# A change to a kernel

A Trainium2 kernel in Tile for eight cores. Each change is traced through the code before it is run; then its result is given, and at the end why.

## The reference

~~~python
import numpy as np
import jax
import jax.numpy as jnp
def _softmax(x, axis=-1):
    return jax.nn.softmax(x, axis=axis)
def _gelu(x):
    return jax.nn.gelu(x, approximate=True)
def _silu(x):
    return jax.nn.silu(x)
def _sigmoid(x):
    return jax.nn.sigmoid(x)
def _layernorm(x, axis=-1, eps=1e-05):
    m = jnp.mean(x, axis=axis, keepdims=True)
    v = jnp.var(x, axis=axis, keepdims=True)
    return (x - m) / jnp.sqrt(v + eps)
def _scatter_add(tgt, idx, src, axis=0):
    return tgt.at[idx].add(src)
def _segment_sum(src, seg, n):
    return jax.ops.segment_sum(src, seg, n)
kernel_name = 'mk_seq_preln_d1_jaxref_r8_d3fe8d'
def setup_float32(seed: int=0):
    np.random.seed(seed)
    _w = jnp.asarray
    def _L0_attn_setup():
        import jax, jax.numpy as jnp
        import numpy as np
        H = 8
        LN_EPS = 1e-05
        key = jax.random.key(0)
        ks = jax.random.split(key, 4)
        B, S, D = (4, 256, 128)
        x = jax.random.normal(ks[0], (B, S, D), dtype=jnp.float32)
        sc = 1.0 / np.sqrt(D)
        Wq = jax.random.normal(ks[1], (D, D), dtype=jnp.float32) * sc
        Wk = jax.random.normal(ks[2], (D, D), dtype=jnp.float32) * sc
        Wv = jax.random.normal(ks[3], (D, D * H), dtype=jnp.float32) * sc
        return {'x': x, 'Wq': Wq, 'bq': jnp.zeros((D,), jnp.float32), 'Wk': Wk, 'bk': jnp.zeros((D,), jnp.float32), 'Wv': Wv, 'bv': jnp.zeros((D * H,), jnp.float32), 'gamma': jnp.ones((D,), jnp.float32), 'beta': jnp.zeros((D,), jnp.float32)}
    _L0_attn_in = _L0_attn_setup()
    def _L0_ffn_setup():
        import jax, jax.numpy as jnp
        import numpy as np
        NUM_EXPERTS = 8
        TOP_K = 2
        D_MODEL = 128
        D_HID = 512
        BATCH, SEQ = (2, 256)
        key = jax.random.key(0)
        ks = jax.random.split(key, 5)
        s = 0.02
        return {'x': jax.random.normal(ks[0], (BATCH, SEQ, D_MODEL), dtype=jnp.float32), 'Wg': jax.random.normal(ks[1], (D_MODEL, NUM_EXPERTS), dtype=jnp.float32) * s, 'bg': jnp.zeros((NUM_EXPERTS,), dtype=jnp.float32), 'W0': jax.random.normal(ks[2], (NUM_EXPERTS, D_MODEL, D_HID), dtype=jnp.float32) * s, 'b0': jnp.zeros((NUM_EXPERTS, D_HID), dtype=jnp.float32), 'W1': jax.random.normal(ks[3], (NUM_EXPERTS, D_MODEL, D_HID), dtype=jnp.float32) * s, 'b1': jnp.zeros((NUM_EXPERTS, D_HID), dtype=jnp.float32), 'W2': jax.random.normal(ks[4], (NUM_EXPERTS, D_HID, D_MODEL), dtype=jnp.float32) * s, 'b2': jnp.zeros((NUM_EXPERTS, D_MODEL), dtype=jnp.float32)}
    _L0_ffn_in = _L0_ffn_setup()
    _d = {'L0_attn_x': _L0_attn_in['x'], 'L0_attn_Wq': _L0_attn_in['Wq'], 'L0_attn_bq': _L0_attn_in['bq'], 'L0_attn_Wk': _L0_attn_in['Wk'], 'L0_attn_bk': _L0_attn_in['bk'], 'L0_attn_Wv': _L0_attn_in['Wv'], 'L0_attn_bv': _L0_attn_in['bv'], 'L0_attn_gamma': _L0_attn_in['gamma'], 'L0_attn_beta': _L0_attn_in['beta'], 'L0_ffn_Wg': _L0_ffn_in['Wg'], 'L0_ffn_bg': _L0_ffn_in['bg'], 'L0_ffn_W0': _L0_ffn_in['W0'], 'L0_ffn_b0': _L0_ffn_in['b0'], 'L0_ffn_W1': _L0_ffn_in['W1'], 'L0_ffn_b1': _L0_ffn_in['b1'], 'L0_ffn_W2': _L0_ffn_in['W2'], 'L0_ffn_b2': _L0_ffn_in['b2']}
    _x0 = _d['L0_attn_x']
    _d['L0_attn_x'] = jax.random.normal(jax.random.fold_in(jax.random.key(0), 1), (2, 2048, 128), dtype=_x0.dtype)
    del _x0
    return _d
def reference_float32(L0_attn_x, L0_attn_Wq, L0_attn_bq, L0_attn_Wk, L0_attn_bk, L0_attn_Wv, L0_attn_bv, L0_attn_gamma, L0_attn_beta, L0_ffn_Wg, L0_ffn_bg, L0_ffn_W0, L0_ffn_b0, L0_ffn_W1, L0_ffn_b1, L0_ffn_W2, L0_ffn_b2):
    def _L0_attn_ref(x, Wq, bq, Wk, bk, Wv, bv, gamma, beta):
        import jax, jax.numpy as jnp
        import numpy as np
        H = 8
        LN_EPS = 1e-05
        B, S, D = x.shape
        dk = D // H
        mu = jnp.mean(x, axis=-1, keepdims=True)
        var = jnp.mean(jnp.square(x - mu), axis=-1, keepdims=True)
        xn = (x - mu) * jax.lax.rsqrt(var + LN_EPS) * gamma + beta
        q = (xn @ Wq + bq).reshape(B, S, H, dk).transpose(0, 2, 1, 3)
        k = (xn @ Wk + bk).reshape(B, S, H, dk).transpose(0, 2, 1, 3)
        v = (xn @ Wv + bv).reshape(B, S, H, D).transpose(0, 2, 1, 3)
        scores = jnp.einsum('bhsd,bhtd->bhst', q, k) / jnp.sqrt(jnp.asarray(dk, x.dtype))
        p = jax.nn.softmax(scores, axis=-1)
        att = jnp.einsum('bhst,bhtd->bhsd', p, v)
        out = att.reshape(S, B, D, H).sum(axis=-1).reshape(B, S, D)
        return out
    def _L0_ffn_ref(x, Wg, bg, W0, b0, W1, b1, W2, b2):
        import jax, jax.numpy as jnp
        import numpy as np
        NUM_EXPERTS = 8
        TOP_K = 2
        D_MODEL = 128
        D_HID = 512
        BATCH, SEQ = (2, 256)
        n, s, d = x.shape
        gate_logits = x @ Wg + bg
        top_vals, top_idx = jax.lax.top_k(gate_logits, TOP_K)
        w = jax.nn.softmax(top_vals, axis=-1)
        combine = jnp.sum(jax.nn.one_hot(top_idx, NUM_EXPERTS, dtype=x.dtype) * w[..., None], axis=-2)
        xf = x.reshape(n * s, d)
        h = jnp.einsum('td,edh->eth', xf, W0) + b0[:, None, :]
        g = jax.nn.silu(jnp.einsum('td,edh->eth', xf, W1) + b1[:, None, :])
        y = jnp.einsum('eth,ehd->etd', h * g, W2) + b2[:, None, :]
        out = jnp.einsum('te,etd->td', combine.reshape(n * s, NUM_EXPERTS), y)
        return out.reshape(n, s, d)
    x = L0_attn_x
    x = x + _L0_attn_ref(_layernorm(x, axis=-1), L0_attn_Wq, L0_attn_bq, L0_attn_Wk, L0_attn_bk, L0_attn_Wv, L0_attn_bv, L0_attn_gamma, L0_attn_beta)
    x = x + _L0_ffn_ref(_layernorm(x, axis=-1), L0_ffn_Wg, L0_ffn_bg, L0_ffn_W0, L0_ffn_b0, L0_ffn_W1, L0_ffn_b1, L0_ffn_W2, L0_ffn_b2)
    return x
_drawn_inputs = setup_float32
def setup_float32(seed=0):
    import zlib
    import numpy as np
    out = dict(_drawn_inputs(seed))
    spreads = {'L0_attn_bq': (0.0, 0.1),
     'L0_attn_bk': (0.0, 2.0),
     'L0_attn_bv': (0.0, 0.1),
     'L0_attn_gamma': (1.0, 0.2),
     'L0_attn_beta': (0.0, 0.1),
     'L0_ffn_bg': (0.0, 0.1),
     'L0_ffn_b0': (0.0, 0.8),
     'L0_ffn_b1': (0.0, 0.8),
     'L0_ffn_b2': (0.0, 0.493)}
    factors = {'L0_ffn_W0': 6.904, 'L0_ffn_W1': 6.964, 'L0_ffn_W2': 6.312}
    for name, (base, spread) in spreads.items():
        noise = np.random.default_rng([zlib.crc32(name.encode()), seed]).standard_normal(out[name].shape)
        drawn = base * np.exp(spread * noise) if base else spread * noise
        out[name] = jnp.asarray(drawn.astype(out[name].dtype))
    for name, factor in factors.items():
        out[name] = (out[name] * factor).astype(out[name].dtype)
    return out
def setup_inputs():
    return {k: jnp.asarray(v).astype(jnp.bfloat16) for k, v in setup_float32(0).items()}
def reference(**inputs):
    out = reference_float32(**{k: v.astype(jnp.float32) for k, v in inputs.items()})
    return jax.tree.map(lambda v: v.astype(jnp.bfloat16), out)
~~~

## The kernel

This version passes the check below.

~~~python
import numpy as np
import concourse.bass as bass
import concourse.tile as tile
from concourse import mybir
from concourse.masks import make_identity
F32 = mybir.dt.float32
BF16 = mybir.dt.bfloat16
F16 = mybir.dt.float16
U32 = mybir.dt.uint32
AF = mybir.ActivationFunctionType
OP = mybir.AluOpType
AX = mybir.AxisListType
EPS = 1e-5
SHIFT = 7.0
def input_shard_spec():
    hp = ("core_b", "hbm")
    return {
        "L0_attn_x": ("core_a", None, None),
        "L0_attn_Wq": (None, hp),
        "L0_attn_bq": (hp,),
        "L0_attn_Wk": (None, hp),
        "L0_attn_bk": (hp,),
        "L0_attn_Wv": (None, hp),
        "L0_attn_bv": (hp,),
    }
def kernel(tc, ins, outs):
    nc = tc.nc
    x = ins["L0_attn_x"]
    out = outs[0]
    pe, dve, act, pool, sp = nc.tensor, nc.vector, nc.scalar, nc.gpsimd, nc.sync
    import contextlib
    with contextlib.ExitStack() as st:
        cst = st.enter_context(tc.sbuf_pool(name="cst", bufs=1))
        wrk = st.enter_context(tc.sbuf_pool(name="wrk", bufs=2))
        slw = st.enter_context(tc.sbuf_pool(name="slw", bufs=1))
        ppool = st.enter_context(tc.sbuf_pool(name="pp", bufs=8))
        psS = st.enter_context(tc.psum_pool(name="psS", bufs=2))
        psP = st.enter_context(tc.psum_pool(name="psP", bufs=1))
        xt = cst.tile([128, 16, 128], BF16, name="xt")
        xsrc = x[0].rearrange("(p n) d -> p n d", n=16)
        wk = cst.tile([128, 32], BF16, name="wk")
        wq = cst.tile([128, 32], BF16, name="wq")
        wv = cst.tile([128, 256], BF16, name="wv")
        gba = cst.tile([128, 1], BF16, name="gba")
        gbb = cst.tile([128, 1], BF16, name="gbb")
        bqr = cst.tile([1, 32], BF16, name="bqr")
        bvr = cst.tile([8, 32], BF16, name="bvr")
        xr = cst.tile([128, 2, 2, 128], BF16, name="xr")
        sp.dma_start(out=xt[:, 0:4, :], in_=xsrc[:, 0:4, :])
        sp.dma_start(out=gba[:], in_=ins["L0_attn_gamma"][:].rearrange("(p o) -> p o", o=1))
        sp.dma_start(out=wk[:], in_=ins["L0_attn_Wk"][:, :])
        sp.dma_start(out=wq[:], in_=ins["L0_attn_Wq"][:, :])
        sp.dma_start(out=xt[:, 4:8, :], in_=xsrc[:, 4:8, :])
        sp.dma_start(out=gbb[:], in_=ins["L0_attn_beta"][:].rearrange("(p o) -> p o", o=1))
        sp.dma_start(out=bqr[:], in_=ins["L0_attn_bq"][:].rearrange("(o c) -> o c", o=1))
        sp.dma_start(out=wv[:], in_=ins["L0_attn_Wv"][:, :])
        sp.dma_start(out=xt[:, 8:12, :], in_=xsrc[:, 8:12, :])
        sp.dma_start(out=xt[:, 12:16, :], in_=xsrc[:, 12:16, :])
        sp.dma_start(out=bvr[:], in_=ins["L0_attn_bv"][:].rearrange("(c k) -> k c", k=8))
        pid = sp.partition_id()
        xrows = x[0][bass.ds((pid % 4) * 512, 512), :]
        w1s = cst.tile([128, 8, 512], BF16, name="w1s")
        w0s = cst.tile([128, 8, 512], BF16, name="w0s")
        w2s = cst.tile([128, 8, 4, 128], BF16, name="w2s")
        w1b = cst.tile([128, 8, 512], BF16, name="w1b")
        w0b = cst.tile([128, 8, 512], BF16, name="w0b")
        W0, W1, W2 = ins["L0_ffn_W0"], ins["L0_ffn_W1"], ins["L0_ffn_W2"]
        wg = cst.tile([128, 8], BF16, name="wg")
        wgb = cst.tile([128, 8], BF16, name="wgb")
        b2 = cst.tile([8, 128], BF16, name="b2")
        for k in range(2):
            es = slice(4 * k, 4 * k + 4)
            for ws, wb, W in ((w1s, w1b, W1), (w0s, w0b, W0)):
                sp.dma_start(out=ws[0:127, es], in_=W[es, 0:127, :].rearrange("e d h -> d e h"))
                sp.dma_start(out=wb[0:127, es], in_=W[es, 127:128, :].rearrange("e o h -> o e h").broadcast_to([127, 4, 512]))
            if k == 0:
                sp.dma_start(out=w1s[127:128, :, :], in_=ins["L0_ffn_b1"][:, :].unsqueeze(0))
                sp.dma_start(out=w0s[127:128, :, :], in_=ins["L0_ffn_b0"][:, :].unsqueeze(0))
                sp.dma_start(out=xr[:], in_=xrows.rearrange("(h p u) d -> p h u d", h=2, u=2))
                sp.dma_start(out=wg[0:127], in_=ins["L0_ffn_Wg"][0:127, :])
                dve.memset(wgb[:], 0.0)
                sp.dma_start(out=wgb[0:127], in_=ins["L0_ffn_Wg"][127:128, :].broadcast_to([127, 8]))
                sp.dma_start(out=wg[127:128], in_=ins["L0_ffn_bg"][:].unsqueeze(0))
                sp.dma_start(out=b2[:], in_=ins["L0_ffn_b2"][:, :])
        for k in range(2):
            es = slice(4 * k, 4 * k + 4)
            sp.dma_start(out=w2s[:, es], in_=W2[es, :, :].rearrange("e (j p) d -> p e j d", p=128))
        scr = cst.tile([128, 1], F32, name="scr")
        zz = cst.tile([128, 512], BF16, name="zz")
        idb = cst.tile([128, 128], BF16, name="idb")
        idf = cst.tile([128, 128], F32, name="idf")
        amat = cst.tile([128, 128], F32, name="amat")
        gw = cst.tile([128, 128], F32, name="gw")
        wvf = cst.tile([128, 32], F32, name="wvf")
        gv = cst.tile([128, 32], F32, name="gv")
        ones1 = cst.tile([8, 128], BF16, name="ones1")
        oneb = cst.tile([1, 1], BF16, name="oneb")
        mhalf = cst.tile([128, 8], F32, name="mhalf")
        ebase = cst.tile([128, 1], F32, name="ebase")
        mone = cst.tile([128, 1], F32, name="mone")
        vall = cst.tile([128, 16, 2, 17], F16, name="vall")
        sgn = cst.tile([128, 2], F32, name="sgn")
        iota = cst.tile([128, 8], F32, name="iota")
        res012 = cst.tile([128, 3, 128], BF16, name="res012")
        res3 = cst.tile([128, 128], BF16, name="res3")
        res = [res012[:, 0], res012[:, 1], res012[:, 2], res3[:]]
        okt = [cst.tile([128, 8], BF16, name=f"okt{k}") for k in range(2)]
        gd1 = cst.tile([128, 8], BF16, name="gd1")
        gd2 = cst.tile([128, 8], BF16, name="gd2")
        onec = cst.tile([128, 1], BF16, name="onec")
        idh = cst.tile([128, 128], F16, name="idh")
        kT = cst.tile([128, 2048], BF16, name="kT")
        qT = [cst.tile([128, 2048], BF16, name=f"qT{h}") for h in range(2)]
        xff = [cst.tile([128, 128], F32, name=f"xff{u}") for u in range(4)]
        ET = mybir.EngineType
        st.enter_context(tc.manual_schedule(engines={ET.PE, ET.Activation, ET.DVE, ET.Pool, ET.SP}))
        dve.memset(idb[:], 0.0)
        pool.affine_select(out=idb[:], in_=idb[:], compare_op=OP.not_equal, fill=1.0, base=0, pattern=[[-1, 128]], channel_multiplier=1)
        dve.memset(scr[:], 1.0)
        act.activation(scr[:], scr[:], AF.Exp)
        dve.memset(zz[:], 0.0)
        def warm(n, tag):
            wm = psP.tile([128, 512], F32, name="wm", tag=tag)
            for _ in range(n):
                pe.matmul(wm[:], zz[:, 0:128], zz[:], start=True, stop=True)
        warm(2, "y")
        warm(2, "h")
        dve.memset(gw[:, 32:96], 0.0)
        dve.tensor_copy(idf[:], idb[:])
        dve.tensor_scalar(amat[:], idf[:], 1.0 / 128.0, None, OP.subtract)
        KPAD = float(np.array([0x3F803F80], dtype=np.uint32).view(np.float32)[0])
        assert -4.0 * SHIFT / 32.0 == -0.875
        QPAD = float(np.array([0xBF60BF60], dtype=np.uint32).view(np.float32)[0])
        def pad(t, c0, c1, v):
            pool.memset(t[96:128, c0 * 512 : c1 * 512].bitcast(F32), v)
        pad(kT, 0, 1, KPAD)
        pad(qT[0], 0, 1, QPAD)
        pool.memset(oneb[:], 1.0)
        pool.memset(mhalf[:], -0.5)
        pool.memset(vall[:], 1.0)
        pool.memset(mone[:], -1.0)
        pool.memset(ones1[:], 1.0)
        pool.memset(ebase[:], 2.718281828459045)
        pad(qT[0], 1, 2, QPAD)
        pad(kT, 1, 4, KPAD)
        for e in range(8):
            pool.memset(iota[:, e : e + 1], float(e))
        for k in range(2):
            pool.memset(sgn[:, k : k + 1], k - 0.5)
        for u in range(4):
            pool.memset(xff[u][:, 127:128], 1.0)
        for u in range(2):
            pool.memset(okt[u][:], 1.0)
        pool.memset(onec[:], 1.0)
        pool.tensor_copy(idh[:], idb[:])
        gbf = cst.tile([128, 2], F32, name="gbf")
        wh = cst.tile([128, 3, 96], BF16, name="wh")
        wvh = cst.tile([128, 32], BF16, name="wvh")
        wvl = cst.tile([128, 32], BF16, name="wvl")
        wr3 = cst.tile([128, 2, 96], BF16, name="wr3")
        bq3 = cst.tile([1, 2, 96], BF16, name="bq3")
        wl = cst.tile([128, 3, 96], BF16, name="wl")
        qb = cst.tile([128, 2], F32, name="qb")
        bvb = cst.tile([128, 32], F32, name="bvb")
        xrb = cst.tile([128, 2, 2, 128], F32, name="xrb")
        xT = cst.tile([128, 2048], BF16, name="xT")
        Rb = cst.tile([96, 2048], F32, name="Rb")
        stt_ = cst.tile([128, 16, 6], F32, name="bnst")
        mv = cst.tile([128, 16, 2], F32, name="mv")
        vv = cst.tile([128, 16], F32, name="vv")
        rr = cst.tile([128, 16], F32, name="rr")
        wps = {}
        def prep_w1():
            dve.tensor_copy(gbf[:, 0:1], gba[:])
            dve.tensor_scalar(gw[:, 0:32], wk[:], gbf[:, 0:1], None, OP.mult)
            dve.tensor_scalar(gw[:, 32:128].rearrange("p (h c) -> p h c", c=48)[:, :, 0:16], wq[:].rearrange("p (h c) -> p h c", h=2), gbf[:, 0:1], None, OP.mult)
            wps["k"] = psP.tile([128, 128], F32, name="wps", tag="pv")
            pe.matmul(wps["k"][:, 0:96], amat[:], gw[:, 0:96], start=True, stop=True)
            rep = wps["k"][:, 0:96].rearrange("p (a c) -> p a c", a=3).unsqueeze(2).broadcast_to([128, 3, 3, 32])
            act.copy(wh[:].rearrange("p a (r c) -> p a r c", r=3), rep)
        def prep_w2():
            rep = wps["k"][:, 0:96].rearrange("p (a c) -> p a c", a=3).unsqueeze(2).broadcast_to([128, 3, 3, 32])
            dve.tensor_tensor(wl[:].rearrange("p a (r c) -> p a r c", r=3), rep, wh[:].rearrange("p a (r c) -> p a r c", r=3), OP.subtract)
        def prep_qb():
            pool.memset(wr3[:], 0.0)
            pool.memset(bq3[:], 0.0)
            for h in range(2):
                hs = slice(h * 16, h * 16 + 16)
                pool.tensor_copy(wr3[:, h].rearrange("p (r c) -> p r c", r=3)[:, :, hs], wq[:, hs].unsqueeze(1).broadcast_to([128, 3, 16]))
                pool.tensor_copy(bq3[:, h].rearrange("p (r c) -> p r c", r=3)[:, :, hs], bqr[:, hs].unsqueeze(1).broadcast_to([1, 3, 16]))
        def qb_mm():
            t = psP.tile([128, 2], F32, name="qbp", tag="pv")
            wps["q"] = t
            for h in range(2):
                pe.matmul(t[0:96, h : h + 1], wr3[:, h, :], gbb[:],
                          start=(h == 0), stop=False, skip_group_check=True)
                pe.matmul(t[0:96, h : h + 1], bq3[:, h, :], oneb[:],
                          start=False, stop=(h == 1), skip_group_check=True)
        def prep_qb2():
            dve.tensor_copy(qb[0:96, :], wps["q"][0:96, :])
        def prep_v():
            dve.tensor_copy(gbf[:, 1:2], gbb[:])
            dve.tensor_reduce(wvf[:], wv[:].rearrange("p (c k) -> p c k", k=8), AX.X, OP.add)
            dve.tensor_scalar(gv[:], wvf[:], gbf[:, 0:1], None, OP.mult)
            t = psP.tile([128, 32], F32, name="wvp", tag="pv")
            wps["v"] = t
            pe.matmul(t[:], amat[:], gv[:], start=True, stop=True)
        def prep_v2():
            t = wps["v"]
            dve.tensor_copy(wvh[:], t[:])
            dve.tensor_tensor(wvl[:], t[:], wvh[:], OP.subtract)
        def prep_bv2():
            t = psP.tile([128, 32], F32, name="bvp", tag="g")
            wps["b"] = t
            pe.matmul(t[:], gbf[:, 1:2].broadcast_to([128, 128]), wvf[:], start=True, stop=False)
            pe.matmul(t[:], ones1[:], bvr[:], start=False, stop=True)
        def prep_bv4():
            dve.tensor_copy(bvb[:], wps["b"][:])
        def prep_bv3():
            for h in range(2):
                pool.tensor_tensor(
                    xrb[:, h].rearrange("p u (a b) -> p (u a) b", b=16), xr[:, h].rearrange("p u (a b) -> p (u a) b", b=16),
                    bvb[:, h * 16 : h * 16 + 16].unsqueeze(1).broadcast_to([128, 16, 16]), OP.add)
        def stats(c, now=True):
            ns = range(4 * c, 4 * c + 4)
            cs = slice(4 * c, 4 * c + 4)
            for n in ns:
                dve.bn_stats(stt_[:, n, :], xt[:, n, :])
            for n in ns:
                dve.bn_aggr(mv[:, n, :], stt_[:, n, :])
            dve.tensor_scalar(vv[:, cs], mv[:, cs, 1], 1.0 + EPS, EPS * EPS, OP.mult, OP.add)
            if now:
                rpow(c)
        def stats_a(c):
            for n in range(4 * c, 4 * c + 4):
                dve.bn_stats(stt_[:, n, :], xt[:, n, :])
        def stats_b(c):
            cs = slice(4 * c, 4 * c + 4)
            for n in range(4 * c, 4 * c + 4):
                dve.bn_aggr(mv[:, n, :], stt_[:, n, :])
            dve.tensor_scalar(vv[:, cs], mv[:, cs, 1], 1.0 + EPS, EPS * EPS, OP.mult, OP.add)
        def rpow(c):
            cs = slice(4 * c, 4 * c + 4)
            pool.tensor_tensor(rr[:, cs], vv[:, cs], mhalf[:, 0:4], OP.pow)
        PT = {}
        def trans(c, eng, tag):
            th = psP.tile([128, 512], BF16, name="th", tag=tag)
            for k in range(4):
                pe.transpose(th[:, k * 128 : k * 128 + 128], xt[:, 4 * c + k, :], idb[:])
            eng(xT[:, c * 512 : c * 512 + 512], th[:])
        def rbc_mm(c, tag="h"):
            rp = psP.tile([128, 512], F32, name="rp", tag=tag)
            PT[("r", c)] = rp
            for k in range(4):
                n = 4 * c + k
                pe.transpose(rp[0:96, k * 128 : k * 128 + 128], rr[:, n : n + 1].broadcast_to([128, 96]), idf[:])
        def rbc_ev(c, eng):
            eng(Rb[:, c * 512 : c * 512 + 512], PT.pop(("r", c))[0:96, :])
        def rbc(c, eng):
            rbc_mm(c)
            rbc_ev(c, eng)
        def proj_mm(j, c, ps):
            sl = slice(c * 512, c * 512 + 512)
            pe.matmul(ps[0:96, :], wh[:, j, :], xT[:, sl], start=True, stop=False)
            pe.matmul(ps[0:96, :], wl[:, j, :], xT[:, sl], start=False, stop=True)
        def proj_tmp(c, ps):
            tmp = wrk.tile([96, 512], F32, name="ptmp", tag="ptmp", bufs=3)
            dve.tensor_tensor(tmp[:], ps[0:96, :], Rb[:, c * 512 : c * 512 + 512], OP.mult)
            return tmp
        def proj_hi(j, c, tmp, eng):
            sl = slice(c * 512, c * 512 + 512)
            if j == 0:
                (act.copy if eng is act else eng.tensor_copy)(kT[0:96, sl], tmp[:])
            elif eng is act:
                act.activation(qT[j - 1][0:96, sl], tmp[:], AF.Identity, bias=qb[0:96, j - 1 : j])
            else:
                eng.tensor_scalar(qT[j - 1][0:96, sl], tmp[:], qb[0:96, j - 1 : j], None, OP.add)
        def proj_lo(j, c, tmp, eng):
            sl = slice(c * 512, c * 512 + 512)
            if j == 0:
                eng.tensor_tensor(kT[64:96, sl], tmp[64:96, :], kT[64:96, sl], OP.subtract)
            else:
                dst = qT[j - 1][32:64, sl]
                eng.scalar_tensor_tensor(dst, tmp[32:64, :], qb[32:64, j - 1 : j], dst, OP.add, OP.subtract)
        def proj_a(j, c, tag):
            ps = psP.tile([128, 512], F32, name="pj", tag=tag)
            proj_mm(j, c, ps)
            PT[(j, c)] = proj_tmp(c, ps)
        def proj_a1(j, c, tag):
            ps = psP.tile([128, 512], F32, name="pj", tag=tag)
            PT[(j, c)] = ps
            pe.matmul(ps[0:96, :], wh[:, j, :], xT[:, c * 512 : c * 512 + 512], start=True, stop=False)
        def proj_a2(j, c):
            ps = PT[(j, c)]
            pe.matmul(ps[0:96, :], wl[:, j, :], xT[:, c * 512 : c * 512 + 512], start=False, stop=True)
            PT[(j, c)] = proj_tmp(c, ps)
        def proj_b(j, c, hi, lo):
            tmp = PT.pop((j, c))
            proj_hi(j, c, tmp, hi)
            proj_lo(j, c, tmp, lo)
        def proj_b1(j, c):
            proj_hi(j, c, PT[(j, c)], dve)
        def proj_b2(j, c):
            proj_lo(j, c, PT[(j, c)], dve)
        def proj_all(j, c, tag, hi, lo):
            ps = psP.tile([128, 512], F32, name="pj", tag=tag)
            proj_mm(j, c, ps)
            tmp = proj_tmp(c, ps)
            proj_hi(j, c, tmp, hi)
            proj_lo(j, c, tmp, lo)
        def vproj(c, tag):
            vp = psP.tile([128, 8, 32], F32, name="vp", tag=tag)
            PT[("v", c)] = vp
            for k in range(8):
                n = 8 * c + k
                tsl = slice(n * 128, n * 128 + 128)
                pe.matmul(vp[:, k, :], xT[:, tsl], wvh[:], start=(k == 0), stop=False, skip_group_check=True)
                pe.matmul(vp[:, k, :], xT[:, tsl], wvl[:], start=False, stop=(k == 7), skip_group_check=True)
        def vproj_b(c):
            cs = slice(8 * c, 8 * c + 8)
            vp = PT.pop(("v", c))
            dve.tensor_tensor(vall[:, cs, :, 0:16], vp[:].rearrange("p k (h c) -> p k h c", h=2),
                              rr[:, cs].unsqueeze(2).unsqueeze(3).broadcast_to([128, 8, 2, 16]), OP.mult)
        wgf = cst.tile([128, 8], F32, name="wgf")
        b2f = cst.tile([8, 128], BF16, name="b2f")
        def prep_expert(e):
            for ws, wb in ((w1s, w1b), (w0s, w0b)):
                pool.tensor_tensor(ws[0:127, e, :], ws[0:127, e, :], wb[0:127, e, :], OP.subtract)
        def prep_gate():
            pool.tensor_tensor(wgf[:], wg[:], wgb[:], OP.subtract)
            pool.tensor_scalar(b2f[:], b2[:], 2.0, None, OP.mult)
        P_ = {}
        S_ = {}
        PV = {}
        ST = {}
        def qk(un, st, keep=0):
            hl, u = un // 2, un % 2
            s = psS.tile([128, 1024], F32, name="S", tag="S")
            if keep:
                pe.matmul(s[:, 0:keep], kT[:, 0:128], qT[0][:, 0:keep], start=True, stop=True)
            for k, (i, c) in enumerate(st):
                o = u * 1024 + c * 512
                pe.matmul(s[:, k * 512 : k * 512 + 512], kT[:, i * 128 : i * 128 + 128], qT[hl][:, o : o + 512], start=True, stop=True)
            S_[(un, tuple(st))] = s
        def ex(un, st):
            s = S_.pop((un, tuple(st)))
            p = ppool.tile([128, 1024], F16, name="p", tag="p")
            act.activation(p[:], s[:], AF.Exp, scale=0.25)
            P_[(un, tuple(st))] = p
        def pvs(un, st, stop=False):
            hl = un // 2
            first = un not in PV
            if first:
                PV[un] = psP.tile([128, 8, 17], F32, name="pvt", tag="pv")
            pv = PV[un]
            p = P_.pop((un, tuple(st)))
            for k, (i, c) in enumerate(st):
                for m in range(4):
                    pe.matmul(pv[:, c * 4 + m, :], p[:, k * 512 + m * 128 : k * 512 + m * 128 + 128], vall[:, i, hl, :],
                              start=(first and k == 0 and m == 0), stop=stop, skip_group_check=True)
        def pre_a(un):
            hl, u = un // 2, un % 2
            pv = PV.pop(un)
            rec = wrk.tile([128, 8], F32, name="rec")
            dve.reciprocal(rec[:], pv[:, :, 16])
            x1 = wrk.tile([128, 128], F32, name="x1")
            x1v = x1[:].rearrange("p (a b) -> p a b", a=8)
            dve.tensor_tensor(x1v, pv[:, :, 0:16], rec[:].unsqueeze(2).broadcast_to([128, 8, 16]), OP.mult)
            ST[un] = dict(x1=x1, rec=rec, silu=un == 3)
        def check(un):
            rec = ST[un]["rec"]
            pool.tensor_scalar(gd1[:], rec[:], 1.6e-5, None, OP.is_gt)
            pool.tensor_scalar(gd2[:], rec[:], 16.0, None, OP.is_lt)
            pool.tensor_tensor(gd1[:], gd1[:], gd2[:], OP.mult)
            pool.tensor_tensor(okt[0][:], okt[0][:], gd1[:], OP.mult)
        FL = {}
        def verdict(k, tag):
            v = psP.tile([1, 8], F32, name="vd", tag=tag)
            pe.matmul(v[:], onec[:], okt[k][:], start=True, stop=True)
            f = cst.tile([1, 1], F32, name=f"vf{k}")
            dve.tensor_reduce(f[:], v[:], AX.X, OP.add)
            fi = cst.tile([1, 1], mybir.dt.int32, name=f"vi{k}")
            dve.tensor_scalar(fi[:], f[:], 1023.5, None, OP.is_lt)
            FL[k] = fi
        def flag(k):
            return nc.values_load_multi_w_load_instructions(FL[k][0:1, 0:1], min_val=0, max_val=1, bass_reorder=False)[1][0]
        def slow_att(un):
            hl, u = un // 2, un % 2
            pv = psP.tile([128, 8, 17], F32, name="pvt", tag="pv")
            PV[un] = pv
            for m in range(8):
                qs = qT[hl][:, u * 1024 + m * 128 : u * 1024 + m * 128 + 128]
                mx = wrk.tile([128, 4], F32, name="mx")
                def score(c):
                    sc = psP.tile([128, 512], F32, name="sc", tag="gh"[c % 2])
                    pe.matmul(sc[:], qs, kT[:, c * 512 : c * 512 + 512], start=True, stop=True)
                    return sc
                for c in range(4):
                    dve.tensor_reduce(mx[:, c : c + 1], score(c)[:], AX.X, OP.max)
                nm = wrk.tile([128, 1], F32, name="nm")
                dve.tensor_reduce(nm[:], mx[:], AX.X, OP.max)
                dve.tensor_scalar(nm[:], nm[:], -0.25, None, OP.mult)
                for c in range(4):
                    p = wrk.tile([128, 512], F16, name="p2")
                    act.activation(p[:], score(c)[:], AF.Exp, scale=0.25, bias=nm[:])
                    pt = psP.tile([128, 512], F16, name="pt", tag="y")
                    for j in range(4):
                        pe.transpose(pt[:, j * 128 : j * 128 + 128], p[:, j * 128 : j * 128 + 128], idh[:])
                    ps = wrk.tile([128, 512], F16, name="ps")
                    dve.tensor_copy(ps[:], pt[:])
                    for j in range(4):
                        i = c * 4 + j
                        pe.matmul(pv[:, m, :], ps[:, j * 128 : j * 128 + 128], vall[:, i, hl, :],
                                  start=(m == 0 and i == 0), stop=(m == 7 and i == 15), skip_group_check=True)
        slow_ = False
        def slow(un):
            nonlocal wrk, slow_
            slow_ = True
            fast, wrk = wrk, slw
            slow_att(un)
            pre_a(un)
            ST[un]["silu"] = True
            pre_a2(un)
            pre_a3(un)
            pre_b(un)
            pre_c(un)
            gate_a(un)
            gate_b(un)
            gate_c(un)
            gate_d(un)
            rs_ = slw.tile([128, 128], BF16, name="rs_")
            ST[un]["res"] = rs_
            for e in range(8):
                ffn_upg(un, e)
                ffn_uph(un, e)
                ffn_nl(un, e)
                ffn_nl2(un, e)
                ffn_down(un, e)
                ffn_acc(un, e)
            pool.tensor_copy(res[un], rs_[:])
            wrk = fast
        def pre_a2(un):
            hl, u = un // 2, un % 2
            x1 = ST[un]["x1"]
            (pool if un in (1, 2) else dve).tensor_tensor(x1[:], x1[:], xrb[:, hl, u, :], OP.add)
        def pre_a3(un):
            x1 = ST[un]["x1"]
            bs = wrk.tile([128, 6], F32, name="bs")
            m2 = wrk.tile([128, 2], F32, name="m2")
            dve.bn_stats(bs[:], x1[:])
            dve.bn_aggr(m2[:], bs[:])
            ve = wrk.tile([128, 1], F32, name="ve")
            (pool if un in (1, 2) else dve).tensor_scalar(ve[:], m2[:, 1:2], EPS, None, OP.add)
            rs = wrk.tile([128, 1], F32, name="rs")
            pool.tensor_tensor(rs[:], ve[:], mhalf[:, 0:1], OP.pow)
            ST[un].update(m2=m2, rs=rs)
        def pre_b(un):
            d = ST[un]
            xn = xff[un]
            (pool if un in (1, 2) else dve).tensor_scalar(xn[:, 0:127], d["x1"][:, 0:127], d["m2"][:, 0:1], d["rs"][:], OP.subtract, OP.mult)
        def pre_c(un, tag="y", between=None):
            d = ST[un]
            xn = xff[un]
            tp = psP.tile([128, 128], F32, name="tp", tag=tag)
            pe.transpose(tp[:], xn[:], idf[:])
            xTb = wrk.tile([128, 128], BF16, name="xTb")
            xTf = wrk.tile([128, 128], F32, name="xTf")
            dve.tensor_copy(xTb[:], tp[:])
            if between:
                between()
            dve.tensor_copy(xTf[:], tp[:])
            d["xTb"], d["xTf"] = xTb, xTf
        def gate_a(un, tag="y"):
            gate_a1(un, tag)
            gate_a2(un)
        def gate_a1(un, tag):
            d = ST[un]
            lg = psP.tile([128, 8], F32, name="lg", tag=tag)
            pe.matmul(lg[:], d["xTf"][:], wgf[:], start=True, stop=True)
            d["lg"] = lg
        def gate_a2(un):
            d = ST[un]
            lg = d["lg"]
            lgs = wrk.tile([128, 8], F32, name="lgs")
            dve.tensor_copy(lgs[:], lg[:])
            m8 = wrk.tile([128, 8], F32, name="m8")
            i8 = wrk.tile([128, 8], U32, name="i8")
            dve.max(m8[:], lgs[:])
            dve.max_index(i8[:], m8[:], lgs[:])
            d["m8"], d["i8"] = m8, i8
        def gate_b(un):
            d = ST[un]
            m8, i8 = d["m8"], d["i8"]
            df = wrk.tile([128, 1], F32, name="df")
            pool.tensor_tensor(df[:], m8[:, 1:2], m8[:, 0:1], OP.subtract)
            e_ = wrk.tile([128, 1], F32, name="ex")
            pool.tensor_tensor(e_[:], ebase[:], df[:], OP.pow)
            idx = wrk.tile([128, 2], F32, name="idx")
            pool.tensor_copy(idx[:], i8[:, 0:2])
            sm = wrk.tile([128, 1], F32, name="sm")
            pool.tensor_scalar(sm[:], e_[:], 1.0, 1.0 if d["silu"] else 2.0, OP.add, OP.mult)
            w1 = wrk.tile([128, 1], F32, name="w1")
            pool.tensor_tensor(w1[:], sm[:], mone[:], OP.pow)
            w2 = wrk.tile([128, 1], F32, name="w2")
            pool.tensor_tensor(w2[:], w1[:], e_[:], OP.mult)
            c1 = wrk.tile([128, 8], F32, name="c1")
            cc = wrk.tile([128, 8], F32, name="cc")
            pool.tensor_scalar(c1[:], iota[:], idx[:, 0:1], w1[:], OP.is_equal, OP.mult)
            pool.tensor_scalar(cc[:], iota[:], idx[:, 1:2], w2[:], OP.is_equal, OP.mult)
            pool.tensor_tensor(cc[:], cc[:], c1[:], OP.add)
            ccb = wrk.tile([128, 8], BF16, name="ccb")
            pool.tensor_copy(ccb[:], cc[:])
            d["cc"], d["ccb"] = cc, ccb
        def gate_b1(un):
            d = ST[un]
            m8 = d["m8"]
            df = wrk.tile([128, 1], F32, name="df")
            dve.tensor_tensor(df[:], m8[:, 1:2], m8[:, 0:1], OP.subtract)
            th = wrk.tile([128, 1], F32, name="thd")
            act.activation(th[:], df[:], AF.Tanh, scale=0.5)
            d["th"] = th
            idx = wrk.tile([128, 2], F32, name="idx")
            dve.tensor_copy(idx[:], d["i8"][:, 0:2])
            oh = wrk.tile([128, 2, 8], F32, name="oh")
            dve.tensor_tensor(oh[:], iota[:].unsqueeze(1).broadcast_to([128, 2, 8]), idx[:].unsqueeze(2).broadcast_to([128, 2, 8]), OP.is_equal)
            d["oh"] = oh
        def gate_b2(un):
            d = ST[un]
            w = wrk.tile([128, 2], F32, name="w12")
            oh = d["oh"]
            dve.tensor_scalar(w[:], sgn[:], d["th"][:], 0.5, OP.mult, OP.add)
            dve.tensor_tensor(oh[:], oh[:], w[:].unsqueeze(2).broadcast_to([128, 2, 8]), OP.mult)
            cc = wrk.tile([128, 8], F32, name="cc")
            dve.tensor_tensor(cc[:], oh[:, 0], oh[:, 1], OP.add)
            ccb = wrk.tile([128, 8], BF16, name="ccb")
            dve.tensor_tensor(ccb[:], oh[:, 0], oh[:, 1], OP.add)
            d["cc"], d["ccb"] = cc, ccb
        def gate_c(un, tag="y"):
            d = ST[un]
            ct = psP.tile([8, 128], BF16, name="ct", tag=tag)
            pe.transpose(ct[:], d["ccb"][:], idb[:])
            cts = wrk.tile([8, 128], BF16, name="cts")
            d["cts"], d["ct"] = cts, ct
            if un != 3 or slow_:
                gate_c2(un)
        def gate_c2(un):
            d = ST[un]
            dve.tensor_copy(d["cts"][:], d["ct"][:])
        def gate_d(un, tag="y"):
            d = ST[un]
            bp = psP.tile([128, 128], F32, name="bp", tag=tag)
            pe.matmul(bp[:], d["cts"][:], (b2 if d["silu"] else b2f)[:], start=True, stop=True)
            d["bp"] = bp
            if un != 3 or slow_:
                gate_d2(un)
        def gate_d2(un):
            d = ST[un]
            dve.tensor_tensor(d["x1"][:], d["x1"][:], d["bp"][:], OP.add)
        def ffn_upg(un, e, big=False):
            d = ST[un]
            if big:
                gh = psS.tile([128, 1024], F32, name="S", tag="S")
                g, h = gh[:, 0:512], gh[:, 512:1024]
            else:
                g = psP.tile([128, 512], F32, name="g", tag="g")[:]
                h = psP.tile([128, 512], F32, name="h", tag="h")[:]
            d[("gh", e)] = (g, h)
            for j in range(4):
                pe.matmul(g[:, j * 128 : j * 128 + 128], w1s[:, e, j * 128 : j * 128 + 128], d["xTb"][:], start=(j == 0), stop=(j == 3), skip_group_check=True)
        def ffn_uph(un, e):
            d = ST[un]
            h = d[("gh", e)][1]
            for j in range(4):
                pe.matmul(h[:, j * 128 : j * 128 + 128], w0s[:, e, j * 128 : j * 128 + 128], d["xTb"][:], start=(j == 0), stop=(j == 3), skip_group_check=True)
        def ffn_nl(un, e):
            d = ST[un]
            g, h = d.pop(("gh", e))
            if d["silu"] or (un == 2 and e >= 6):
                f = 1.0 if d["silu"] else 2.0
                sl = wrk.tile([128, 512], BF16, name="sl", bufs=4)
                act.activation(sl[:], g, AF.Silu)
                if e in (1, 2, 4, 5, 6) or f == 2.0:
                    hc = wrk.tile([128, 512], BF16, name="hc", bufs=4)
                    act.activation(hc[:], h, AF.Copy, scale=f)
                    h = hc[:]
                d[("s", e)] = (sl, h)
            else:
                t = wrk.tile([128, 512], F32, name="t")
                act.activation(t[:], g, AF.Tanh, scale=0.5)
                s = wrk.tile([128, 512], F32, name="s")
                dve.scalar_tensor_tensor(s[:], t[:], 1.0, g, OP.add, OP.mult)
                d[("s", e)] = (s, h)
        def ffn_nl2(un, e):
            d = ST[un]
            s, h = d.pop(("s", e))
            uu = wrk.tile([128, 512], BF16, name="uu", bufs=4)
            dve.tensor_tensor(uu[:], s[:], h, OP.mult)
            d[("u", e)] = uu
        def ffn_down(un, e, tag="y"):
            d = ST[un]
            uu = d.pop(("u", e))
            y = psP.tile([128, 128], F32, name="yt", tag=tag) if tag else psS.tile([128, 1024], F32, name="S", tag="S")[:, 0:128]
            for j in range(4):
                pe.matmul(y[:, :], uu[:, j * 128 : j * 128 + 128], w2s[:, e, j, :], start=(j == 0), stop=(j == 3))
            d[("y", e)] = y
        def ffn_acc(un, e):
            d = ST[un]
            y = d.pop(("y", e))
            acc = d["x1"]
            if e == 7:
                if "res" not in d:
                    d["res"] = res[un]
                acc = d["res"]
            dve.scalar_tensor_tensor(acc if e == 7 and acc is res[un] else acc[:], y[:, :], d["cc"][:, e : e + 1], d["x1"][:], OP.mult, OP.add)
        outr = out[:, :, :].rearrange("b s d -> (b s) d").rearrange("(r h p u) d -> h u p r d", r=8, h=2, u=2)
        outr2 = out[:, :, :].rearrange("b s d -> (b s) d").rearrange("(r h p u) d -> h p r (u d)", r=8, h=2, u=2)[0]
        def send(src, n):
            evt = cst.tile([128, 8, n * 128], BF16, name=f"ev{n}")
            with tc.collective(replica_groups=[list(range(8))], shared_outs=[evt[:]], sems=1) as cc:
                (recv,) = cc.sems
                cc.remote_dma_broadcast_einops(evt[:], src, remote_sem=recv, repeat="R p f -> S p R f")
                cc.wait_inc(recv, 16, acquire=[evt[:]])
            if n == 3:
                sp.dma_start(out=outr2, in_=evt[:, :, 0:256])
                sp.dma_start(out=outr[1, 0], in_=evt[:, :, 256:384])
            else:
                sp.dma_start(out=outr[1, 1], in_=evt[:])
        acp, dcp = act.copy, dve.tensor_copy
        A = [[(0, 0), (1, 0)], [(2, 0), (3, 0)], [(0, 1), (1, 1)], [(2, 1), (3, 1)]]
        F = [[(i, 0), (i, 1)] for i in range(16)]
        trans(0, acp, "g")
        stats(0)
        warm(3, "h")
        prep_w1()
        trans(1, acp, "y")
        prep_qb()
        rbc(0, acp)
        stats(1)
        prep_w2()
        k0 = psS.tile([128, 1024], F32, name="S", tag="S")
        q0 = psS.tile([128, 1024], F32, name="S", tag="S")
        proj_mm(0, 0, k0[:, 0:512])
        proj_mm(1, 0, q0[:, 0:512])
        qb_mm()
        rbc_mm(1)
        warm(4, "y")
        tk = proj_tmp(0, k0[:, 0:512])
        tq = proj_tmp(0, q0[:, 0:512])
        proj_hi(0, 0, tk, act)
        prep_qb2()
        stats_a(2)
        proj_hi(1, 0, tq, act)
        pad(qT[0], 2, 4, QPAD)
        proj_lo(0, 0, tk, pool)
        rbc_ev(1, acp)
        proj_lo(1, 0, tq, dve)
        stats_b(2)
        rpow(2)
        trans(2, acp, "g")
        trans(3, acp, "pv")
        p1 = psP.tile([128, 512], F32, name="pj", tag="y")
        proj_mm(1, 1, p1)
        qk(0, A[0])
        ex(0, A[0])
        p2 = psP.tile([128, 512], F32, name="pj", tag="h")
        proj_mm(0, 1, p2)
        qk(0, A[1])
        tq = proj_tmp(1, p1)
        pad(qT[1], 0, 4, QPAD)
        proj_hi(1, 1, tq, dve)
        tk = proj_tmp(1, p2)
        proj_lo(1, 1, tq, dve)
        rbc_mm(2, "g")
        p1 = psP.tile([128, 512], F32, name="pj", tag="y")
        proj_mm(0, 2, p1)
        rbc_ev(2, acp)
        ex(0, A[1])
        proj_hi(0, 1, tk, dve)
        proj_lo(0, 1, tk, pool)
        qk(0, A[2])
        ex(0, A[2])
        p2 = psP.tile([128, 512], F32, name="pj", tag="h")
        proj_mm(0, 3, p2)
        qk(0, A[3])
        ex(0, A[3])
        stats_a(3)
        stats_b(3)
        rpow(3)
        qk(0, F[4])
        prep_v()
        prep_bv2()
        tk = proj_tmp(2, p1)
        prep_v2()
        prep_bv4()
        proj_hi(0, 2, tk, dve)
        proj_lo(0, 2, tk, pool)
        PT[(0, 3)] = None
        seq = [(un, F[i]) for un in range(4) for i in range(16)]
        seq[0:4] = [(0, st) for st in A]
        ev = {}
        def k3_tmp():
            PT[(0, 3)] = proj_tmp(3, p2)
        def at(g, f, *a):
            ev.setdefault(g, []).append((f, a))
        at(4, rbc_mm, 3, "y")
        at(5, rbc_ev, 3, acp)
        at(5, vproj, 0, "pv")
        at(5, vproj_b, 0)
        at(5, k3_tmp)
        at(5, proj_b, 0, 3, dve, pool)
        at(8, vproj, 1, "h")
        at(8, vproj_b, 1)
        at(8, prep_gate)
        for j, c, g1, g2, g3, tag in ((1, 2, 6, 7, 8, "y"), (2, 0, 9, 10, 11, "g"), (1, 3, 11, 12, 13, "y"),
                                      (2, 1, 13, 14, 15, "h"), (2, 2, 15, 16, 25, "g"), (2, 3, 17, 19, 29, "h")):
            at(g1, proj_a1, j, c, tag)
            at(g2, proj_a2, j, c)
            if c < 2 or j < 2:
                at(g3, proj_b, j, c, dve, dve)
            else:
                at(g3, proj_b1, j, c)
                at(g3 + 2, proj_b2, j, c)
        at(12, prep_bv3)
        for e, g in enumerate((9, 11, 12, 17, 22, 24, 26, 28)):
            at(g, prep_expert, e)
        for un in range(3):
            o = 16 * (un + 1)
            at(o, pre_a, un)
            at(o, pre_a2, un)
            at(o, pre_a3, un)
            at(o, pre_b, un)
            at(o + 3, pre_c, un)
            at(o + 4, gate_a, un)
            at(o + 4, gate_b, un)
            at(o + 10, gate_c, un)
            at(o + 12, gate_d, un)
            for e in range(8):
                at(o + 4 + 2 * e, ffn_upg, un, e)
                at(o + 4 + 2 * e, ffn_uph, un, e)
                at(o + 4 + 2 * e, ffn_nl, un, e)
                at(o + 4 + 2 * e + (e == 7), ffn_nl2, un, e)
                g = o + 7 + 2 * e + (e == 6)
                at(g, ffn_down, un, e)
                at(g, ffn_acc, un, e)
            at(o + 2, check, un)
        order = (gate_c, gate_d, ffn_uph, pre_c, pre_a2, ffn_nl, pre_a3, pre_b, gate_a, gate_b, ffn_nl2, ffn_down, ffn_acc)
        order_b = (ffn_uph, ffn_acc, ffn_nl, gate_a, gate_b, ffn_nl2)
        for g in range(4, 64):
            evs = ev.get(g, [])
            def run(*fs):
                for f, a in evs:
                    if f in fs:
                        f(*a)
            if g == 63:
                evs = [(f, a) for f, a in evs if f is not ffn_acc]
            ex(*seq[g])
            last = g % 16 == 0
            if g % 16 == 4 and g > 16:
                qk(*seq[g + 1])
                run(ffn_upg)
                run(ffn_down)
                pvs(*seq[g - 1])
            else:
                run(ffn_upg)
                if g < 16 or g % 16 == 1:
                    qk(*seq[g + 1])
                for k in {4: (), 5: (), 6: (0, 1), 7: (2, 3), 8: (4, 5), 9: (6, 7), 10: (8, 9)}.get(g, (g - 1,)):
                    pvs(*seq[k], stop=last)
                run(pre_a)
                if 16 <= g < 63 and g % 16 != 1:
                    qk(*seq[g + 1])
            for f in (order_b if g % 16 == 4 and g > 16 else order):
                run(f)
            for f, a in evs:
                if f not in order and f not in (ffn_upg, pre_a):
                    f(*a)
        rest = [x for g in range(64, 80) for x in ev.get(g, [])]
        def rem(f, e):
            for f_, a in rest:
                if f_ is f and a[1] == e:
                    f(*a) if f is not ffn_upg else f(*a, True)
        def wsm(n):
            wm = psP.tile([128, 512], F32, name="wms", tag="pv")
            for _ in range(n):
                pe.matmul(wm[:], zz[:, 0:128], zz[:], start=True, stop=True)
        rem(ffn_upg, 6)
        rem(ffn_uph, 6)
        pvs(*seq[63], stop=True)
        pre_a(3)
        check(3)
        pre_a2(3)
        pre_a3(3)
        rem(ffn_upg, 7)
        rem(ffn_uph, 7)
        ffn_down(2, 5, "h")
        rem(ffn_nl, 6)
        wsm(4)
        rem(ffn_nl, 7)
        rem(ffn_nl2, 6)
        verdict(0, "pv")
        ffn_down(2, 6, None)
        pre_b(3)
        ffn_acc(2, 4)
        rem(ffn_nl2, 7)
        pre_c(3, "pv", lambda: ffn_acc(2, 5))
        fA = flag(0)
        ffn_down(2, 7, "y")
        ffn_acc(2, 6)
        ffn_acc(2, 7)
        yt = ("y", "g", "h")
        with tc.If(fA == 0, preferred_fallthrough_block=True) as cond:
            ffn_upg(3, 0)
            ffn_uph(3, 0)
            ffn_nl(3, 0)
            ffn_upg(3, 1, True)
            ffn_uph(3, 1)
            gate_a1(3, "pv")
            ffn_nl2(3, 0)
            ffn_nl(3, 1)
            gate_a2(3)
            gate_b1(3)
            ffn_upg(3, 2, True)
            ffn_uph(3, 2)
            ffn_nl(3, 2)
            gate_b2(3)
            for e in range(8):
                if e > 0:
                    ffn_nl2(3, e)
                if e + 3 < 8:
                    ffn_upg(3, e + 3, e % 3 != 0)
                    ffn_uph(3, e + 3)
                    ffn_nl(3, e + 3)
                if e == 3:
                    gate_c2(3)
                if e == 4:
                    gate_d2(3)
                if e == 7:
                    ffn_acc(3, 5)
                ffn_down(3, e, ("y", "pv", "y", "pv", "y", "pv", "y", "h")[e])
                if e > 0 and e != 6:
                    ffn_acc(3, e - 1)
                if e == 2:
                    gate_c(3, "pv")
                if e == 3:
                    gate_d(3, "y")
            ffn_acc(3, 7)
        with cond.Else():
            for un in range(4):
                slow(un)
        send(res012[:].rearrange("p u d -> p (u d)"), 3)
        send(res3[:], 1)
~~~

## The check

Each version is built for the chip and then run in the instruction-level simulator with its race detector on. The run must end, and the outputs must be finite and agree with the reference within bounds. A version can fail by a data race, a semaphore race, a deadlock, NaN or inf, wrong values, a read of memory that it has not written, or a refusal by the build. The simulator fills memory that was never written with NaN and refuses most reads of bytes that still belong to an earlier tile. Tile gives a tile its slot at its first write; tiles of one tag take their slots in the order in which the code first writes them, while other ready work may be reordered; a deadlock over slots is found when the kernel is built. The race detector takes semaphore waits and drains, with what follows from them, as order. Queue order serves between TensorE's matmuls and transposes, except in the row-tile case below; on another engine it does not order a compute instruction's write after an earlier compute instruction's read, whatever the distance. It also counts as data races, when nothing orders them, two engines on one PSUM bank and 32-partition quadrant, reads included; two matmuls from different row tiles of one tiling mode into one bank and quadrant; and two Pool instructions in which different Q7 cores both read or both write the same 16 partitions, the cores being counted from each operand's start partition. A wait on an engine's compute instruction covers its earlier compute instructions. Most reads of SBUF or PSUM bytes last written under another tensor's name are refused, padding included.

## Change 1, to the kernel above

~~~diff
--- before.py
+++ after.py
@@ -575,11 +575,11 @@
         def ffn_nl(un, e):
             d = ST[un]
             g, h = d.pop(("gh", e))
-            if d["silu"] or (un == 2 and e >= 6):
+            if d["silu"] or un == 2 and e >= 5:
                 f = 1.0 if d["silu"] else 2.0
                 sl = wrk.tile([128, 512], BF16, name="sl", bufs=4)
                 act.activation(sl[:], g, AF.Silu)
-                if e in (1, 2, 4, 5, 6) or f == 2.0:
+                if e in (1, 2, 4, 5, 6, 7) and (un, e) != (2, 5) or f == 2.0 and e != 5:
                     hc = wrk.tile([128, 512], BF16, name="hc", bufs=4)
                     act.activation(hc[:], h, AF.Copy, scale=f)
                     h = hc[:]
@@ -594,7 +594,10 @@
             d = ST[un]
             s, h = d.pop(("s", e))
             uu = wrk.tile([128, 512], BF16, name="uu", bufs=4)
-            dve.tensor_tensor(uu[:], s[:], h, OP.mult)
+            if (un, e) == (2, 5) and not d["silu"]:
+                dve.scalar_tensor_tensor(uu[:], s[:], 2.0, h, OP.mult, OP.mult)
+            else:
+                dve.tensor_tensor(uu[:], s[:], h, OP.mult)
             d[("u", e)] = uu
         def ffn_down(un, e, tag="y"):
             d = ST[un]
@@ -737,8 +740,9 @@
             for e in range(8):
                 at(o + 4 + 2 * e, ffn_upg, un, e)
                 at(o + 4 + 2 * e, ffn_uph, un, e)
-                at(o + 4 + 2 * e, ffn_nl, un, e)
-                at(o + 4 + 2 * e + (e == 7), ffn_nl2, un, e)
+                late = 4 if un == 2 and e == 5 else 0
+                at(o + 4 + 2 * e + late, ffn_nl, un, e)
+                at(o + 4 + 2 * e + max(late, e == 7), ffn_nl2, un, e)
                 g = o + 7 + 2 * e + (e == 6)
                 at(g, ffn_down, un, e)
                 at(g, ffn_acc, un, e)
@@ -792,28 +796,29 @@
         pre_a3(3)
         rem(ffn_upg, 7)
         rem(ffn_uph, 7)
-        ffn_down(2, 5, "h")
+        rem(ffn_nl, 5)
+        rem(ffn_nl2, 5)
         rem(ffn_nl, 6)
         wsm(4)
+        verdict(0, "pv")
         rem(ffn_nl, 7)
+        ffn_down(2, 5, "h")
+        pre_b(3)
         rem(ffn_nl2, 6)
-        verdict(0, "pv")
+        pre_c(3, "pv", lambda: ffn_acc(2, 4))
+        fA = flag(0)
         ffn_down(2, 6, None)
-        pre_b(3)
-        ffn_acc(2, 4)
-        rem(ffn_nl2, 7)
-        pre_c(3, "pv", lambda: ffn_acc(2, 5))
-        fA = flag(0)
-        ffn_down(2, 7, "y")
+        ffn_acc(2, 5)
         ffn_acc(2, 6)
-        ffn_acc(2, 7)
-        yt = ("y", "g", "h")
         with tc.If(fA == 0, preferred_fallthrough_block=True) as cond:
             ffn_upg(3, 0)
             ffn_uph(3, 0)
             ffn_nl(3, 0)
+            rem(ffn_nl2, 7)
             ffn_upg(3, 1, True)
             ffn_uph(3, 1)
+            ffn_down(2, 7, "y")
+            ffn_acc(2, 7)
             gate_a1(3, "pv")
             ffn_nl2(3, 0)
             ffn_nl(3, 1)
@@ -824,6 +829,8 @@
             ffn_nl(3, 2)
             gate_b2(3)
             for e in range(8):
+                if e == 7:
+                    ffn_acc(3, 5)
                 if e > 0:
                     ffn_nl2(3, e)
                 if e + 3 < 8:
@@ -834,8 +841,6 @@
                     gate_c2(3)
                 if e == 4:
                     gate_d2(3)
-                if e == 7:
-                    ffn_acc(3, 5)
                 ffn_down(3, e, ("y", "pv", "y", "pv", "y", "pv", "y", "h")[e])
                 if e > 0 and e != 6:
                     ffn_acc(3, e - 1)
~~~

### Trace

1. The hunks in order.
 - `ffn_nl`: the Silu form now also covers (un 2, e 5), and the `hc` copy is added for (3,7) and skipped for e 5 of tile 2. Tags `sl`, `hc` (4 slots each), PSUM `g`, `h`.
 - `ffn_nl2`: (2,5) uses a `scalar_tensor_tensor` with factor 2.0, reading `sl` and PSUM `h`.
 - Event table: `ffn_nl` and `ffn_nl2` of (2,5) move from 62 to 66.
 - Tail: `ffn_nl`/`ffn_nl2` for 5 are added; `verdict`, `pre_b`, `pre_c`, `flag`, downs and accs are reordered; `yt` is dropped.
 - Inside `tc.If`: `ffn_nl2`, `ffn_down` and `ffn_acc` of (2,7) move in.
 - The loop over e: `ffn_acc(3, 5)` moves ahead of `ffn_nl2(3, 7)`.

2. Values for (2,5). Tiles 0 to 2 fold 1/2 into the gate (`1.0 if d["silu"] else 2.0` in `sm`), so s must be 2·silu(g). For (2,5), `sl` is silu(g), no `hc` is made (`e in (...) and (un, e) != (2, 5)` is false, and `f == 2.0 and e != 5` is false), and nl2 forms sl·2.0·h. For (2,6) and (2,7), `hc` = 2h and the plain product follows. Both equal 2·silu·h. In `slow(2)`, e 5 has `silu` True: no `hc`, f = 1, and the test `not d["silu"]` sends it to the plain product. All agree.

3. Operand legality. `dve.scalar_tensor_tensor(uu[:], s[:], 2.0, h, ...)` has `sl` in SBUF as bf16 and `h` in PSUM as fp32, with bf16 output to SBUF. The Trainium skill's PSUM page allows VectorE at most one tensor input from PSUM; there is one. The scalar is an immediate.

4. Is every deferred event executed once? For (2,5), 48+4+10+4 = 66, which lies in `range(64, 80)`, and `rem(ffn_nl, 5)` and `rem(ffn_nl2, 5)` fetch it. (2,7) nl2: `max(late, e == 7)` gives 1, so 67, fetched by `rem(ffn_nl2, 7)` in the If. `ffn_upg`/`ffn_uph` of 5 still run at 62 and leave `("gh", 5)`. `ffn_down(2,4)` runs at 63, and its acc, filtered at 63, is now the lambda of `pre_c`. Each pop has its entry.

5. Do tags `g` and `h` survive from 62 to the tail? At 63 no `ffn_upg` falls (52+2e is even); the down at 63 uses `y`, and `pvs`, `wsm` and `verdict` use `pv`. The next `h` user is `ffn_down(2, 5, "h")`, after nl2 (2,5), the last reader of that `h`. The next `g` user is `ffn_upg(3, 0)`, after the Silu of 5. Its `h` half needs the y tile of (2,5) released: `ffn_acc(2, 5)` stands before the If. No cycle there.

6. S slots (2), in write order: (2,6) on A, (2,7) on B, y of `ffn_down(2, 6, None)` on A, (3,1) on B, (3,2) on A, (3,4) on B, (3,5) on A, (3,7) on B. A is freed for y6 by Silu 6 and `hc` 6 on ACT, both earlier. B is freed for (3,1) by Silu 7 and `hc` 7, before the If; the later DVE nl2 reads only the SBUF copy. A is freed for (3,2) by `ffn_acc(2, 6)`, before the If. Later reuses wait on ACT reads only, since e 4 and 5 keep `hc`.

7. Could the fixed engine orders in the tail form a cycle?
 - PE: upg/uph 6, pvs 63, upg/uph 7, wsm, verdict, down 5, transpose, down 6.
 - ACT: Silu 5, Silu/hc 6, Silu/hc 7.
 - DVE: pre_a to pre_a3 (3), nl2 5, verdict reduce and compare, pre_b, nl2 6, xTb copy, acc 4, xTf copy, acc 5, acc 6.
 The verdict needs `check(3)` on Pool, emitted before it. Down 5 needs nl2 5, ahead on DVE. The transpose needs pre_b and the `pv` release by the reduce, both ahead. Down 6 needs nl2 6, ahead of the copy that waits for the transpose. Acc 4 needs the down from 63. `flag(0)` comes after the compare on DVE, and on PE after the transpose; no producer of the flag stands behind it. Every wait points backward.

8. Inside the If. DVE nl2 (2,7) reads `sl` and `hc` 7, written by ACT before the branch. Down (2,7) takes `y`, freed by acc (2,4). Acc (2,7) follows and frees `y` for `ffn_down(3, 0, "y")`. PE at `ffn_upg(3, 3)` (tags `g`,`h`) waits for nl2 (3,0), which on DVE follows acc (2,7), whose matmul is earlier on PE. `gate_a1(3, "pv")` needs the xTf copy, done outside. No loop closes.

9. Rotating tags. `sl`: 5, 6, 7, (3,0), then (3,1) on the slot of 5, (3,2) on that of 6, and (3,3) on that of (3,0), whose reader nl2 is already queued. `hc`: (2,6), (2,7), (3,1), (3,2), then (3,4), (3,5), (3,6), (3,7); the new (3,7) takes (3,4)'s slot and is emitted in trip e = 4, after nl2 (3,4) in the same trip. `uu`: (2,7) is read by its down before the slot returns four tiles later. Tile 2's `cc` and `x1`, read now in the If, sit in 2-slot tags; tile 3 uses the other slot of each, and no third tile follows.

10. Does the Else path miss anything? If `fA` is not 0, `ffn_acc(2,7)` never runs, so `res012[:, 2]` is not written by DVE; but `slow(un)` for all four ends in `pool.tensor_copy(res[un], rs_[:])`. If the branch is taken, acc (2,7) fills it before `send`. Tiles written outside and read in one branch only also existed before as `xTb` and `xTf` of tile 3. How the builder releases such tiles in the other branch is not in the printed lines.

11. `ffn_acc(3, 5)` moved. Its down is emitted at e = 5 with tag `pv`; acc (3,4) ran at e = 5, so the in-place chain on x1 stays 4, 5, 6, 7. nl2 (3,7) has no tie to it. `yt` is read nowhere; `name="yt"` is only a string.

12. PSUM banks. nl2 (2,5) on DVE reads bank `h` after PE's matmuls of 62; ACT reads only `g`, another bank. The new `hc` (3,7) read is on ACT, as is its Silu, so no second engine reads that S tile.

13. Weighing: no fault was found on either branch. The riskiest new access is the (2,7) work inside the If, reading tiles made before it; it is closed by Silu/hc 7 and `ffn_acc(2, 4)` standing ahead of the branch, so `y` and B are free. The forecast is a pass, the remaining doubt being tile release across the branch.

Verdict before the run: it passes the check (chance of passing: 86 in 100).

### Result

The version passed the check.

## Why change 1 passed

A near version gave wrong values:

~~~text
AssertionError: relative error 9.745110e-02 > 2e-2
assert 0.09745110079870212 < 0.02
~~~

From that version to this one:

~~~diff
--- before.py
+++ after.py
@@ -576,5 +576,5 @@
             d = ST[un]
             g, h = d.pop(("gh", e))
-            if d["silu"] or (un == 2 and e >= 5):
+            if d["silu"] or un == 2 and e >= 5:
                 f = 1.0 if d["silu"] else 2.0
                 sl = wrk.tile([128, 512], BF16, name="sl", bufs=4)
@@ -595,5 +595,8 @@
             s, h = d.pop(("s", e))
             uu = wrk.tile([128, 512], BF16, name="uu", bufs=4)
-            dve.tensor_tensor(uu[:], s[:], h, OP.mult)
+            if (un, e) == (2, 5) and not d["silu"]:
+                dve.scalar_tensor_tensor(uu[:], s[:], 2.0, h, OP.mult, OP.mult)
+            else:
+                dve.tensor_tensor(uu[:], s[:], h, OP.mult)
             d[("u", e)] = uu
         def ffn_down(un, e, tag="y"):
~~~

Expert 5 of tile 2 is the easiest place to lose a factor. For tiles 0 to 2 `gate_b` halves the combine weights through `1.0 if d["silu"] else 2.0` in `sm`, and the Tanh form makes up for it: (t + 1)·g is 2·silu(g). The Silu form gives silu(g) alone, so the 2 must come from elsewhere. For (2,6) and (2,7) it comes from `hc` with `scale=f`. For (2,5) the condition with `(un, e) != (2, 5)` and `f == 2.0 and e != 5` makes no `hc`, so only `dve.scalar_tensor_tensor(uu[:], s[:], 2.0, h, OP.mult, OP.mult)` supplies it.

The near version ran `dve.tensor_tensor(uu[:], s[:], h, OP.mult)` there. Expert 5 then entered tile 2 at half weight, finite but wrong, as `relative error 9.745110e-02 > 2e-2` reports. The message does not name the tile; the arithmetic of the code does. The other differing line only drops parentheses, which leaves the condition the same.

The `not d["silu"]` test keeps `slow(2)` on the plain product, since its weights are whole (not run, as far as the output shows). The new operands are legal: the Trainium skill's PSUM page allows VectorE one tensor input from PSUM, and only `h` is there.

On a chip. No chip run of this version is shown, and a pass in the simulator leaves that open.

The trace in hindsight. The forecast was right. Step 2 decided it: it traced the 2 through `sm`, `hc` and the new `scalar_tensor_tensor`. Step 6 is false in "since e 4 and 5 keep `hc`": the S tiles reused by (3,4), (3,5) and (3,7) are those of (3,1), (3,2) and (3,4), so e 1, 2 and 4 matter, and all three are in the list. Step 8 is false in "PE at `ffn_upg(3, 3)` (tags `g`,`h`) waits for nl2 (3,0)": that call writes `g` only, which Silu frees on ACT; `h` is first written in `ffn_uph(3, 3)`, where the wait falls. Both conclusions stand. Step 10's "`ffn_acc(2,7)` never runs" holds only for the call in the If arm: `slow(2)` calls it as well, with `rs_` as its target, so `res012[:, 2]` is still written only by the Pool copy. Step 10 left tile release across the branch open as unprinted; the result settles that the build accepts it. Nothing printed shows that the Else arm ran.

To carry over. When one iteration moves from a Tanh form that yields twice the silu to a Silu form, follow the factor 2 from the combine weight to the product for that exact tile and expert, on the slow path as well.
